# A change to a kernel

A Trainium2 kernel in Tile for eight cores. Each change is traced through the code before it is run; then its result is given, and at the end why.

## The inputs

From the reference program:

~~~python
kernel_name = 'mk_sandwich_d2_jaxref_r8_893c63'
~~~

The reference program's inputs, by name, type and shape, before any split over the cores:

~~~text
L0_attn_x: bfloat16 [4, 512, 256]
L0_attn_A_log: bfloat16 [256, 16]
L0_attn_D: bfloat16 [256]
L0_attn_W_xproj: bfloat16 [96, 256]
L0_attn_W_dt: bfloat16 [256, 64]
L0_attn_b_dt: bfloat16 [256]
L0_ffn_gamma: bfloat16 [256]
L0_ffn_beta: bfloat16 [256]
L0_ffn_weight: bfloat16 [256, 256]
L0_ffn_bias: bfloat16 [256]
L0_ffn_alpha: bfloat16 [256]
L1_attn_W_delta: bfloat16 [256, 128]
L1_attn_W_dt: bfloat16 [128, 256]
L1_attn_b_dt: bfloat16 [256]
L1_attn_W_B: bfloat16 [256, 16]
L1_attn_W_C: bfloat16 [256, 16]
L1_attn_A_log: bfloat16 [256, 16]
L1_attn_D: bfloat16 [256]
L1_ffn_gate_w: bfloat16 [16, 256]
L1_ffn_w1: bfloat16 [16, 176, 256]
L1_ffn_w2: bfloat16 [16, 256, 176]
L1_ffn_w3: bfloat16 [16, 176, 256]
L1_ffn_sw1: bfloat16 [352, 256]
L1_ffn_sw2: bfloat16 [256, 352]
L1_ffn_sw3: bfloat16 [352, 256]
~~~

## The kernel

This version passes the check below.

~~~python
from concourse import mybir
from concourse import replica_groups as rg
from concourse.masks import make_identity
F32 = mybir.dt.float32
BF = mybir.dt.bfloat16
I32 = mybir.dt.int32
HF = mybir.dt.float16
AF = mybir.ActivationFunctionType
ALU = mybir.AluOpType
ET = mybir.EngineType
EPS = 1e-5
NG = 8
SEG = 130
def input_shard_spec():
    return {}
def kernel(tc, ins, outs):
    nc = tc.nc
    V, S, P, T = nc.vector, nc.scalar, nc.gpsimd, nc.tensor
    out = outs[0]
    with (
        tc.sbuf_pool(name="const", bufs=1) as cst,
        tc.sbuf_pool(name="work", bufs=2) as wk,
        tc.psum_pool(name="big", bufs=2) as pbig,
        tc.psum_pool(name="misc", bufs=2) as pmisc,
        tc.psum_pool(name="acc", bufs=2) as pacc,
        tc.manual_schedule(),
    ):
        st_in = [[cst.tile([128, 32], HF, name=f"sti{l}{c}") for c in range(2)] for l in range(2)]
        st_out = [[cst.tile([128, 32], HF, name=f"sto{l}{c}") for c in range(2)] for l in range(2)]
        og = cst.tile([128, 8, 2, 256], BF, name="og")
        WG = [cst.tile([128, 8, 768], BF, name=f"wg{s}") for s in range(3)]
        shared = [st_in[l][c][:] for l in range(2) for c in range(2)] + [og[:]] + [w[:] for w in WG]
        xs2 = cst.tile([128, 2, 256], BF, name="xs2")
        xs = [xs2[:, c, :] for c in range(2)]
        w1n = cst.tile([128, 3, 256], BF, name="w1n")
        w3n = cst.tile([128, 3, 256], BF, name="w3n")
        w2n = cst.tile([128, 2, 384], BF, name="w2n")
        def arms(engines):
            for arm in tc.SwitchCoreId(engines, n=128):
                yield arm.logical, arm.logical % 8, arm.node_id_4
        S.preload_act_table_set("natural_log_exp_and_others")
        x_in = ins["L0_attn_x"]
        for _, r, _n in arms([ET.SP]):
            b, q = r // 2, r % 2
            nc.sync.dma_start(
                out=xs2[:], in_=x_in[b].rearrange("(c q p) d -> q p c d", c=2, q=2)[q]
            )
        def load(shape, src, name, dt=BF):
            t = cst.tile(shape, dt, name=name)
            nc.sync.dma_start(out=t[:], in_=src)
            return t
        def brow(src, name):
            return load([128, 256], src[:].unsqueeze(0).broadcast_to([128, 256]), name)
        wx = load([96, 256], ins["L0_attn_W_xproj"][:, :], "wx")
        wdt0 = load([128, 2, 64], ins["L0_attn_W_dt"][:, :].rearrange("(k p) r -> p k r", p=128), "wdt0")
        al0 = load([128, 2, 16], ins["L0_attn_A_log"][:, :].rearrange("(k p) n -> p k n", p=128), "al0")
        bd0 = load([1, 256], ins["L0_attn_b_dt"][:].unsqueeze(0), "bd0")
        al1 = load([128, 2, 16], ins["L1_attn_A_log"][:, :].rearrange("(k p) n -> p k n", p=128), "al1")
        D0 = brow(ins["L0_attn_D"], "D0")
        fw = load([128, 2, 256], ins["L0_ffn_weight"][:, :].rearrange("(k p) i -> p k i", p=128), "fw")
        gbr = cst.tile([4, 128], BF, name="gbr")
        nc.sync.dma_start(out=gbr[0:2, :], in_=ins["L0_ffn_gamma"][:].rearrange("(k p) -> k p", p=128))
        nc.sync.dma_start(out=gbr[2:4, :], in_=ins["L0_ffn_beta"][:].rearrange("(k p) -> k p", p=128))
        fbias = load([1, 256], ins["L0_ffn_bias"][:].unsqueeze(0), "fbias")
        alpha = brow(ins["L0_ffn_alpha"], "alpha")
        w1f = ins["L1_ffn_w1"][:, :, :].rearrange("e i d -> (e i) d")
        w3f = ins["L1_ffn_w3"][:, :, :].rearrange("e i d -> (e i) d")
        w2, sw1, sw2, sw3 = ins["L1_ffn_w2"], ins["L1_ffn_sw1"], ins["L1_ffn_sw2"], ins["L1_ffn_sw3"]
        for _, r, _n in arms([ET.SP]):
            j0 = r * 384
            nr = min(384, 2816 - j0)
            ns = nr // 128
            nc.sync.dma_start(out=w1n[:, 0:ns, :], in_=w1f[j0:j0 + nr, :].rearrange("(s p) d -> p s d", p=128))
            nc.sync.dma_start(out=w3n[:, 0:ns, :], in_=w3f[j0:j0 + nr, :].rearrange("(s p) d -> p s d", p=128))
            j = j0
            while j < j0 + nr:
                e = j // 176
                je = min((e + 1) * 176, j0 + nr)
                nc.sync.dma_start(
                    out=w2n[:, :, j - j0:je - j0],
                    in_=w2[e, :, j - e * 176:je - e * 176].rearrange("(k p) i -> p k i", p=128),
                )
                j = je
            if ns < 3:
                ms = (3 - ns) * 128
                nc.sync.dma_start(out=w1n[:, ns:3, :], in_=sw1[0:ms, :].rearrange("(s p) d -> p s d", p=128))
                nc.sync.dma_start(out=w3n[:, ns:3, :], in_=sw3[0:ms, :].rearrange("(s p) d -> p s d", p=128))
                nc.sync.dma_start(out=w2n[:, :, nr:384], in_=sw2[:, 0:ms].rearrange("(k p) i -> p k i", p=128))
        wdel = load([128, 2, 128], ins["L1_attn_W_delta"][:, :].rearrange("(k p) r -> p k r", p=128), "wdel")
        wdt1 = load([128, 256], ins["L1_attn_W_dt"][:, :], "wdt1")
        bd1 = load([1, 256], ins["L1_attn_b_dt"][:].unsqueeze(0), "bd1")
        wbc = cst.tile([128, 2, 32], BF, name="wbc")
        nc.sync.dma_start(out=wbc[:, :, 0:16], in_=ins["L1_attn_W_B"][:, :].rearrange("(k p) n -> p k n", p=128))
        nc.sync.dma_start(out=wbc[:, :, 16:32], in_=ins["L1_attn_W_C"][:, :].rearrange("(k p) n -> p k n", p=128))
        D1 = brow(ins["L1_attn_D"], "D1")
        gw = load([16, 256], ins["L1_ffn_gate_w"][:, :], "gw")
        s1n = load([96, 256], sw1[256:352, :], "s1n")
        s3n = load([96, 256], sw3[256:352, :], "s3n")
        s2n = load([128, 2, 96], sw2[:, 256:352].rearrange("(k p) i -> p k i", p=128), "s2n")
        idf = cst.tile([128, 128], F32, name="idf")
        idh = cst.tile([128, 128], HF, name="idh")
        idb = cst.tile([128, 128], BF, name="idb")
        epst = cst.tile([128, 2], F32, name="epst")
        P.memset(epst[:, 0:1], EPS)
        P.memset(epst[:, 1:2], EPS * EPS)
        make_identity(nc, idb[:])
        P.tensor_copy(idh[:], idb[:])
        P.tensor_copy(idf[:], idb[:])
        ones = cst.tile([1, 128], BF, name="ones")
        P.memset(ones[:], 1.0)
        zrow = cst.tile([1, 256], BF, name="zrow")
        P.memset(zrow[:], 0.0)
        NAA = 5
        aas = [cst.tile([128, NG, SEG], F32, name=f"aa{i}") for i in range(NAA)]
        bbs = [cst.tile([128, NG, SEG], HF, name=f"bb{i}") for i in range(NAA)]
        for i in range(NAA):
            P.memset(aas[i][:, :, 0:2], 0.0)
            P.memset(bbs[i][:, :, 0:1], 0.0)
        for l in range(2):
            for c in range(2):
                P.memset(st_in[l][c][:], 0.0)
        def mps(shape, dt=F32):
            return pmisc.tile(shape, dt, name="mps")
        with tc.collective(replica_groups=[list(range(8))], shared_outs=shared, sems=21) as cc:
            sst = {}
            si = 0
            for l in range(2):
                for c in range(2):
                    for g in range(4):
                        sst[l, c, g] = cc.sems[si]
                        si += 1
            s_out = cc.sems[si:si + 4]
            s_w = cc.sems[si + 4]
            for _, r, _n in arms([ET.Pool]):
                for l in range(2):
                    for c in range(2):
                        for g4 in range(4):
                            if r % 2 == 1 or c == 1:
                                cc.wait_inc(sst[l, c, g4], 16, acquire=[st_in[l][c][:, g4 * 8:(g4 + 1) * 8]])
            selE = cst.tile([16, 16, 176], HF, name="selE")
            def rstd_of(var_ap, scale=1.0, eps=0):
                r = wk.tile([128, 1], F32, name="rstd", bufs=8)
                S.activation(r[:], var_ap, AF.Ln, bias=epst[:, eps:eps + 1], scale=scale)
                S.activation(r[:], r[:], AF.Exp, scale=-0.5)
                return r
            def rstd_dve(var_ap):
                k = 0.703952253
                a = wk.tile([128, 1], F32, name="hv", bufs=4)
                b = wk.tile([128, 1], F32, name="hb", bufs=4)
                t = wk.tile([128, 1], F32, name="nt", bufs=4)
                r = wk.tile([128, 1], F32, name="rstd", bufs=8)
                V.tensor_scalar(a[:], var_ap, EPS, 1.0 / (k * k), ALU.add, ALU.mult)
                V.tensor_scalar(b[:], var_ap, EPS, 0.5, ALU.add, ALU.mult)
                V.tensor_scalar(r[:].bitcast(I32), a[:].bitcast(I32), -0.5, float(0x5F1FFFF9), ALU.mult, ALU.add)
                V.scalar_tensor_tensor(t[:], r[:], a[:], r[:], ALU.mult, ALU.mult)
                V.scalar_tensor_tensor(r[:], t[:], 2.38924456, r[:], ALU.subtract, ALU.mult)
                V.scalar_tensor_tensor(t[:], r[:], b[:], r[:], ALU.mult, ALU.mult)
                V.scalar_tensor_tensor(r[:], t[:], 1.5, r[:], ALU.subtract, ALU.mult)
                return r
            def stats(src):
                st = wk.tile([128, 6], F32, name="st", bufs=8)
                mv = wk.tile([128, 2], F32, name="mv", bufs=8)
                V.bn_stats(st[:], src)
                V.bn_aggr(mv[:], st[:])
                return mv
            def transposed(src16, name):
                ps = mps([128, 2, 128], HF)
                for k in range(2):
                    T.transpose(ps[:, k, :], src16[:, k * 128:(k + 1) * 128], idh[:])
                xT = wk.tile([128, 2, 128], HF, name=name, bufs=4)
                S.copy(xT[:], ps[:])
                return xT
            def neg_exp(al, name):
                a = cst.tile([128, 32], F32, name=name)
                S.activation(a[:], al[:].rearrange("p k n -> p (k n)"), AF.Exp)
                return a
            dg = [cst.tile([128, 32, 128], HF, name=f"dg{l}") for l in range(2)]
            wxT = cst.tile([128, 2, 96], BF, name="wxT")
            wdT0 = cst.tile([64, 256], BF, name="wdT0")
            pres = {}
            scr = [[nc.dram_tensor(f"scr{l}{c}", [24, 128], HF) for c in range(2)] for l in range(2)]
            done = 0
            def attn_pre(l, c, x):
                mv = stats(x)
                rs = rstd_of(mv[:, 1:2])
                yield (0.5, 0.9)
                xh = wk.tile([128, 256], HF, name="xh")
                V.tensor_scalar(xh[:], x, mv[:, 0:1], rs[:], ALU.subtract, ALU.mult)
                xT = transposed(xh, "xT")
                yield (0.2, 1.2)
                if l == 0:
                    ps = mps([96, 128])
                    for k in range(2):
                        T.matmul(ps[:], wxT[:, k, :], xT[:, k, :], start=(k == 0), stop=(k == 1))
                    pj = wk.tile([96, 128], HF, name="pj")
                    S.copy(pj[:], ps[:])
                    dtp, bc, base, rows = pj[0:64, :], pj[64:96, :], 64, pj[72:96, :]
                else:
                    ps = mps([128, 128])
                    for k in range(2):
                        T.matmul(ps[:], wdel[:, k, :], xT[:, k, :], start=(k == 0), stop=(k == 1))
                    dpt = wk.tile([128, 128], HF, name="dpt")
                    S.copy(dpt[:], ps[:])
                    ps2 = mps([32, 128])
                    for k in range(2):
                        T.matmul(ps2[:], wbc[:, k, :], xT[:, k, :], start=(k == 0), stop=(k == 1))
                    bct = wk.tile([32, 128], HF, name="bct")
                    S.copy(bct[:], ps2[:])
                    dtp, bc, base, rows = dpt[:], bct[:], 0, bct[8:32, :]
                yield (0.5, 0.0)
                BC = [wk.tile([128, 16, 128], HF, name=f"bc{i}") for i in range(2)]
                first = l == 0 and c == 0
                if not first:
                    nc.sync.dma_start(out=scr[l][c][:, :], in_=rows[:])
                    nc.sync.dma_start(
                        out=BC[0][:, 8:16, :], in_=scr[l][c][0:8, :].unsqueeze(0).broadcast_to([128, 8, 128])
                    )
                    nc.sync.dma_start(
                        out=BC[1][:], in_=scr[l][c][8:24, :].unsqueeze(0).broadcast_to([128, 16, 128])
                    )
                wdT = wdT0 if l == 0 else wdt1
                bd = bd0 if l == 0 else bd1
                ps = mps([128, 2, 128])
                for k in range(2):
                    T.matmul(ps[:, k, :], wdT[:, k * 128:(k + 1) * 128], dtp, start=True, stop=False)
                    T.matmul(ps[:, k, :], bd[:, k * 128:(k + 1) * 128], ones[:], start=False, stop=True)
                e = wk.tile([128, 2, 128], F32, name="sp")
                S.activation(e[:], ps[:], AF.Abs)
                S.activation(e[:], e[:], AF.Exp, scale=-1.0)
                S.activation(e[:], e[:], AF.Ln, bias=1.0)
                def bcast(i, g):
                    pb = pbig.tile([128, NG, 128], F32, name="pb")
                    for n in range(NG):
                        row = base + i * 16 + g * NG + n
                        T.matmul(
                            pb[:, n, :], idh[base:base + 32, row:row + 1].broadcast_to([32, 128]), bc,
                            start=True, stop=True,
                        )
                    S.copy(BC[i][:, g * NG:(g + 1) * NG, :], pb[:])
                bcast(0, 0)
                yield (0.0, 2.6)
                dt = wk.tile([128, 2, 128], HF, name="dt")
                V.scalar_tensor_tensor(dt[:], ps[:], 0.0, e[:], ALU.max, ALU.add)
                u = wk.tile([128, 2, 128], HF, name="u")
                V.tensor_tensor(u[:], dt[:], xT[:], ALU.mult)
                pres[l, c] = p = dict(dt=dt, u=u, B=BC[0], C=BC[1])
                p["ready"] = 1
                yield (0.5, 0.5)
                p["ready"] = 4
                p["c0"] = True
                if first:
                    bcast(0, 1)
                    bcast(1, 0)
                yield (0.0, 1.0)
                xn = wk.tile([128, 256], F32, name="xn")
                P.tensor_scalar(xn[:], x, mv[:, 0:1], rs[:], ALU.subtract, ALU.mult)
                dx = wk.tile([128, 256], F32, name="dx")
                P.tensor_tensor(dx[:], xn[:], (D0, D1)[l][:], ALU.mult)
                p["dx"] = dx
                if first:
                    bcast(1, 1)
                p["c"] = True
            yps = {}
            STG = [(0, 0), (0, 1), (1, 0), (1, 1)]
            def can_prep(i):
                p = pres.get(STG[i // 4])
                return p is not None and p.get("ready", 0) > min(i % 2, 1)
            def prep(i):
                prep_a(i)
                if i != 15:
                    prep_b(i)
            def prep_b(i):
                p = pres[STG[i // 4]]
                k, g = divmod(i % 4, 2)
                bb = bbs[i % NAA]
                (V if i in (0, 1, 8, 12) else P).tensor_tensor(
                    bb[:, :, 2:SEG],
                    p["u"][:, k, :].unsqueeze(1).broadcast_to([128, NG, 128]),
                    p["B"][:, g * NG:(g + 1) * NG, :],
                    ALU.mult,
                )
            def prep_a(i):
                l, c = STG[i // 4]
                p = pres[l, c]
                k, g = divmod(i % 4, 2)
                aa = aas[i % NAA]
                pd = pbig.tile([128, NG, 128], F32, name="pb")
                step = NG if i % 4 else NG // 2
                for n0 in range(0, NG, step):
                    for n in range(n0, n0 + step):
                        T.matmul(pd[:, n, :], dg[l][:, (i % 4) * NG + n, :], p["dt"][:, k, :], start=True, stop=True)
                    S.activation(aa[:, n0:n0 + step, 2:SEG], pd[:, n0:n0 + step, :], AF.Exp)
            def state_in(i):
                l, c = STG[i // 4]
                V.tensor_copy(
                    bbs[i % NAA][:, :, 1:2], st_in[l][c][:, (i % 4) * 8:(i % 4 + 1) * 8].unsqueeze(2)
                )
            def scan(i, h, hh):
                l, c = STG[i // 4]
                if i % 4 == 0 and h == 0:
                    yps[l, c] = yp = pacc.tile([128, 256], F32, name="yp")
                    T.matmul(yp[:], zrow[:, 0:128], zrow[:], start=True, stop=False, skip_group_check=True)
                aa, bb = aas[i % NAA], bbs[i % NAA]
                w = slice(h * NG // 2, (h + 1) * NG // 2)
                V.tensor_tensor_scan(
                    hh[:, w, :].rearrange("p n t -> p (n t)"),
                    aa[:, w, :].rearrange("p n t -> p (n t)"),
                    bb[:, w, :].rearrange("p n t -> p (n t)"),
                    0.0, ALU.mult, ALU.add,
                )
            def state_out(i, hh):
                l, c = STG[i // 4]
                w = slice(i % 4 * 8, i % 4 * 8 + 8)
                so = st_out[l][c]
                V.tensor_copy(so[:, w].unsqueeze(2), hh[:, :, SEG - 1:SEG])
                for lg, r, node in arms([ET.Pool]):
                    dc = c if r % 2 == 0 else 1
                    if r % 2 == 0 or c == 0:
                        pi = rg.get_cc_xor_peer_info(lg, 1, node_id_4=node)
                        cc.remote_dma(
                            st_in[l][dc][:, w], so[:, w],
                            remote_sem=sst[l, dc, i % 4], pid=pi.peer_pid,
                            routing_id=pi.peer_routing_id, dma_engine_mask=pi.peer_dma_mask,
                        )
            def readout(i, hh):
                l, c = STG[i // 4]
                k, g = divmod(i % 4, 2)
                yp = yps[l, c]
                hc = wk.tile([128, NG, 128], HF, name="hc", bufs=3)
                (P if i % 4 == 2 else V).tensor_tensor(hc[:], hh[:, :, 2:SEG], pres[l, c]["C"][:, g * NG:(g + 1) * NG, :], ALU.mult)
                late.append((i, yp, k, hc))
                if i % 4 == 3:
                    accumulate()
            late = []
            def finish_scans():
                l, c = STG[3]
                hh = wk.tile([128, NG, SEG], HF, name="hh", bufs=3)
                hc = wk.tile([128, NG, 128], HF, name="hc", bufs=3)
                for h in range(2):
                    scan(15, h, hh)
                    w = slice(h * NG // 2, (h + 1) * NG // 2)
                    V.tensor_tensor(
                        hc[:, w, :], hh[:, w, 2:SEG], pres[l, c]["C"][:, NG + h * NG // 2:NG + (h + 1) * NG // 2, :],
                        ALU.mult,
                    )
                    for n in range(h * NG // 2, (h + 1) * NG // 2):
                        T.matmul(
                            yps[l, c][:, 128:256], hc[:, n, :], idh[:], start=False,
                            stop=(n == NG - 1), skip_group_check=True,
                        )
                    if h:
                        state_out(15, hh)
            def accumulate():
                while late:
                    accumulate_one(*late.pop(0))
            def accumulate_one(i, yp, k, hc):
                for n in range(NG):
                    T.matmul(
                        yp[:, k * 128:(k + 1) * 128], hc[:, n, :], idh[:], start=False,
                        stop=(i % 4 == 3 and n == NG - 1), skip_group_check=True,
                    )
            def yout(l, c):
                y = wk.tile([128, 256], F32, name="y")
                V.tensor_tensor(y[:], yps[l, c][:], pres[l, c]["dx"][:], ALU.add)
                return y
            def residual(x, y_ap, name, res, outap=None, rstd=rstd_of):
                mv = stats(y_ap)
                rs = rstd(mv[:, 1:2])
                yield (0.5, 0.9) if rstd is rstd_of else (1.9, 0.0)
                t = wk.tile([128, 256], F32, name="rt")
                V.tensor_scalar(t[:], y_ap, mv[:, 0:1], rs[:], ALU.subtract, ALU.mult)
                if outap is None:
                    xo = wk.tile([128, 256], F32, name=name, bufs=1)
                    V.tensor_tensor(xo[:], t[:], x, ALU.add)
                    res[name] = xo[:]
                else:
                    V.tensor_tensor(outap, t[:], x, ALU.add)
            X = {}
            def ffn(c):
                y = yout(0, c)
                yield from residual(xs[c], y[:], f"x1_{c}", X)
                x = X[f"x1_{c}"]
                mv = stats(x)
                rs = rstd_of(mv[:, 1:2], scale=1.0 + EPS, eps=1)
                yield 1.1, 0.9
                z = wk.tile([128, 256], F32, name="z")
                V.tensor_scalar(z[:], x, mv[:, 0:1], rs[:], ALU.subtract, ALU.mult)
                ps = mps([128, 2, 128])
                for k in range(2):
                    T.transpose(ps[:, k, :], z[:, k * 128:(k + 1) * 128], idf[:])
                aT = wk.tile([128, 2, 128], BF, name="aT")
                for k in range(2):
                    S.activation(aT[:, k, :], ps[:, k, :], AF.Sign, scale=gbf[:, k:k + 1], bias=gbf[:, 2 + k:3 + k])
                yield 0.2, 2.6
                fp = mps([128, 256])
                T.matmul(fp[:], aT[:, 0, :], fwT[:, 0, :], start=True, stop=False)
                T.matmul(fp[:], aT[:, 1, :], fwT[:, 1, :], start=False, stop=False)
                T.matmul(fp[:], ones[:], fbias[:], start=False, stop=True)
                f = wk.tile([128, 256], F32, name="f")
                V.tensor_tensor(f[:], fp[:], alpha[:], ALU.mult)
                yield from residual(x, f[:], f"x2_{c}", X)
                yield from attn_pre(1, c, X[f"x2_{c}"])
            def moe(c):
                last = c == 1
                rstd = rstd_dve if last else rstd_of
                y = yout(1, c)
                yield from residual(X[f"x2_{c}"], y[:], f"x3_{c}", X, rstd=rstd)
                x = X[f"x3_{c}"]
                mv = stats(x)
                rs = rstd(mv[:, 1:2])
                yield (2.4, 0.0) if last else (1.1, 0.9)
                while done < 16:
                    yield 0.0, 0.3
                if not last:
                    S.preload_act_table_set("silu_and_others")
                xh = wk.tile([128, 256], HF, name="xh")
                V.tensor_scalar(xh[:], x, mv[:, 0:1], rs[:], ALU.subtract, ALU.mult)
                xT = transposed(xh, "xT")
                yield 0.2, 1.6
                gp = mps([128, 16])
                for k in range(2):
                    T.matmul(gp[:], xT[:, k, :], gwT[:, k, :], start=(k == 0), stop=(k == 1))
                order = [r * 3 + s for s in range(3) for r in range(8)] + [24]
                groups = [order[i:i + 4] for i in range(0, 25, 4)]
                acc = pacc.tile([128, 256], F32, name="yp")
                wr = wk.tile([128, 24, 128], BF, name="wr", bufs=2)
                pend = {}
                lag = 1 if last else 2
                def up(gi):
                    gr = groups[gi]
                    nb = len(gr)
                    R = 96 if gr[0] == 24 else 128
                    pab = pbig.tile([128, 2, 4, 128], F32, name="pb")
                    for i, j in enumerate(gr):
                        for m in range(2):
                            for k in range(2):
                                if j < 24:
                                    o = m * 256 + k * 128
                                    lh = WG[j % 3][:, j // 3, o:o + 128]
                                else:
                                    lh = sT[:, m, k, :]
                                T.matmul(pab[0:R, m, i, :], lh, xT[:, k, :], start=(k == 0), stop=(k == 1))
                    sl = wk.tile([128, 4, 128], BF, name="sl", bufs=3)
                    S.activation(sl[0:R, 0:nb, :], pab[0:R, 0, 0:nb, :], AF.Silu)
                    pend[gi] = sl, pab
                def mid(gi):
                    gr = groups[gi]
                    nb = len(gr)
                    R = 96 if gr[0] == 24 else 128
                    sl, pab = pend[gi]
                    hp = wk.tile([128, 4, 128], BF, name="hp", bufs=5)
                    V.tensor_tensor(hp[0:R, 0:nb, :], sl[0:R, 0:nb, :], pab[0:R, 1, 0:nb, :], ALU.mult)
                    pend[gi] = hp
                def gate(gi):
                    js = [j for j in groups[gi] if j < 22]
                    if js:
                        pw = mps([128, 4, 128])
                        for i, j in enumerate(js):
                            T.matmul(pw[:, i, :], sE[:, j * 128:(j + 1) * 128], wT[:], start=True, stop=True)
                        S.copy(wr[:, gi * 4:gi * 4 + len(js), :], pw[:, 0:len(js), :])
                def weigh(gi):
                    nr = sum(j < 22 for j in groups[gi])
                    hw = None
                    if nr:
                        hw = wk.tile([128, 4, 128], BF, name="hw", bufs=4)
                        (V if last else P).tensor_tensor(
                            hw[:, 0:nr, :], pend[gi][:, 0:nr, :], wr[:, gi * 4:gi * 4 + nr, :], ALU.mult
                        )
                    pend[gi] = pend[gi], hw
                nd = [0]
                def down(gi):
                    hp, hw = pend.pop(gi)
                    for i, j in enumerate(groups[gi]):
                        if j < 24:
                            src = hw if j < 22 else hp
                            lh, rh = src[:, i, :], WG[j % 3][:, j // 3, 512:768]
                        else:
                            lh, rh = hp[0:96, i, :], s2T[:]
                        T.matmul(acc[:], lh, rh, start=(nd[0] == 0), stop=(nd[0] == 24))
                        nd[0] += 1
                m8 = wk.tile([128, 8], F32, name="m8")
                V.max(m8[:], gp[:])
                nm = wk.tile([128, 1], F32, name="nm")
                V.tensor_scalar(nm[:], m8[:, 0:1], -0.5, None, ALU.mult)
                th = wk.tile([128, 16], F32, name="th")
                S.activation(th[:], gp[:], AF.Tanh, bias=nm[:], scale=0.5)
                up(0)
                yield 0.4, 1.0
                ex = wk.tile([128, 16], F32, name="ex")
                den = wk.tile([128, 16], F32, name="den")
                sm = wk.tile([128, 1], F32, name="sm")
                V.tensor_scalar(den[:], th[:], -1.0, 1.0, ALU.mult, ALU.add)
                V.reciprocal(den[:], den[:])
                V.scalar_tensor_tensor(ex[:], th[:], 1.0, den[:], ALU.add, ALU.mult)
                V.tensor_reduce(sm[:], ex[:], mybir.AxisListType.X, ALU.add)
                V.reciprocal(sm[:], sm[:])
                mk = wk.tile([128, 16], F32, name="mk")
                V.tensor_scalar(mk[:], gp[:], m8[:, 1:2], sm[:], ALU.is_ge, ALU.mult)
                w = wk.tile([128, 16], HF, name="w")
                V.tensor_tensor(w[:], ex[:], mk[:], ALU.mult)
                up(1)
                ps = mps([16, 128], HF)
                T.transpose(ps[:], w[:], idh[:])
                wT = wk.tile([16, 128], HF, name="wT")
                S.copy(wT[:], ps[:])
                sE = selE[:].rearrange("e a b -> e (a b)")
                gate(0)
                yield 0.6, 0.8
                for g in range(7):
                    mid(g)
                    if g < 6:
                        gate(g + 1)
                    if g + 2 < 7:
                        up(g + 2)
                    if g == 6 and last:
                        S.preload_act_table_set("natural_log_exp_and_others")
                    weigh(g)
                    if g >= lag:
                        down(g - lag)
                    yield 0.6 + 0.35 * last, 1.3
                for g in range(7 - lag, 7):
                    down(g)
                yield 0.0, 1.0
                yield from residual(
                    x, acc[:], None, X, outap=og[:, 0, c, :], rstd=rstd_of if last else rstd_dve
                )
                for lg, r, node in arms([ET.Pool]):
                    if r:
                        pi = rg.get_cc_xor_peer_info(lg, r, node_id_4=node)
                        cc.remote_dma(
                            og[:, r, c, :], og[:, 0, c, :], remote_sem=s_out[c * 2 + r % 2], pid=pi.peer_pid,
                            routing_id=pi.peer_routing_id, dma_engine_mask=pi.peer_dma_mask,
                        )
                    else:
                        for q in range(2):
                            tot = sum(
                                bin(rg.get_cc_xor_peer_info(lg ^ o, o, node_id_4=node).peer_dma_mask).count("1")
                                for o in range(1, 8) if o % 2 == q
                            )
                            ranks = slice(2, 8, 2) if q == 0 else slice(1, 8, 2)
                            cc.wait_inc(s_out[c * 2 + q], tot, acquire=[og[:, ranks, c, :]])
                ov = out[:, :, :].rearrange("b (c q p) d -> c q p b d", c=2, q=2)
                iv = og[:].rearrange("p (b q) c d -> c q p b d", q=2)
                for _lg, r, _node in arms([ET.SP]):
                    if r == 0:
                        for q in range(2):
                            nc.sync.dma_start(out=ov[c, q], in_=iv[c, q])
            gbf = cst.tile([128, 4], F32, name="gbf")
            fwT = cst.tile([128, 2, 256], BF, name="fwT")
            gwT = cst.tile([128, 2, 16], BF, name="gwT")
            sT = cst.tile([128, 2, 2, 96], BF, name="sT")
            s2T = cst.tile([96, 256], BF, name="s2T")
            wmy = [cst.tile([128, 768], BF, name=f"wmy{s}") for s in range(3)]
            def ffn_weights():
                ps = mps([128, 4], BF)
                T.transpose(ps[:], gbr[:], idb[0:4, 0:4])
                S.copy(gbf[:], ps[:])
                yield 0.0, 0.5
                sgs = []
                for k in range(2):
                    mv = stats(fw[:, k, :])
                    nmu = wk.tile([128, 1], F32, name="nmu")
                    V.tensor_scalar(nmu[:], mv[:, 0:1], -1.0, None, ALU.mult)
                    sg = wk.tile([128, 256], BF, name="sg")
                    S.activation(sg[:], fw[:, k, :], AF.Sign, bias=nmu[:])
                    sgs.append(sg)
                yield 1.5, 1.0
                for k in range(2):
                    ps = mps([128, 2, 128], BF)
                    for i in range(2):
                        T.transpose(ps[:, i, :], sgs[k][:, i * 128:(i + 1) * 128], idb[:])
                    S.copy(fwT[:, :, k * 128:(k + 1) * 128], ps[:])
                    yield 0.0, 1.0
            wtot = [0]
            def moe_weights(s):
                ps = mps([128, 768], BF)
                for k in range(2):
                    T.transpose(ps[:, k * 128:(k + 1) * 128], w1n[:, s, k * 128:(k + 1) * 128], idb[:])
                    T.transpose(ps[:, 256 + k * 128:256 + (k + 1) * 128], w3n[:, s, k * 128:(k + 1) * 128], idb[:])
                    T.transpose(ps[:, 512 + k * 128:512 + (k + 1) * 128], w2n[:, k, s * 128:(s + 1) * 128], idb[:])
                S.copy(wmy[s][:], ps[:])
            def moe_send(piece):
                s, f = divmod(piece, 3)
                f = slice(f * 256, f * 256 + 256)
                wtot[0] += cc.remote_dma_broadcast_einops(
                    WG[s][:, :, f], wmy[s][:, f], remote_sem=s_w, repeat="R p f -> S p R f"
                )
                if piece == 8:
                    cc.wait_inc(s_w, wtot[0], acquire=[w[:] for w in WG])
            def shared_weights():
                ps = mps([128, 2, 16], BF)
                for k in range(2):
                    T.transpose(ps[:, k, :], gw[:, k * 128:(k + 1) * 128], idb[0:16, 0:16])
                S.copy(gwT[:], ps[:])
                yield 0.0, 3.0
                ps = mps([128, 2, 2, 96], BF)
                for m, sn in enumerate((s1n, s3n)):
                    for k in range(2):
                        T.transpose(ps[:, m, k, :], sn[:, k * 128:(k + 1) * 128], idb[0:96, 0:96])
                S.copy(sT[:], ps[:])
                yield 0.0, 3.0
                ps = mps([96, 256], BF)
                for k in range(2):
                    T.transpose(ps[:, k * 128:(k + 1) * 128], s2n[:, k, :], idb[:])
                S.copy(s2T[:], ps[:])
            ps = mps([128, 2, 96], BF)
            for k in range(2):
                T.transpose(ps[:, k, :], wx[:, k * 128:(k + 1) * 128], idb[0:96, 0:96])
            p0 = attn_pre(0, 0, xs[0])
            p1 = attn_pre(0, 1, xs[1])
            next(p0)
            V.tensor_copy(wxT[:], ps[:])
            ps = mps([64, 256], BF)
            for k in range(2):
                T.transpose(ps[:, k * 128:(k + 1) * 128], wdt0[:, k, :], idb[:])
            next(p0)
            V.tensor_copy(wdT0[:], ps[:])
            A0 = neg_exp(al0, "A0")
            for n in range(8):
                V.tensor_scalar(dg[0][:, n, :], idh[:], A0[:, n:n + 1], -1.0, ALU.mult, ALU.mult)
            next(p0)
            P.tensor_copy(selE[:], idh[0:16, 0:16].unsqueeze(2).broadcast_to([16, 16, 176]))
            P.tensor_scalar(A0[:], A0[:], -1.0, 1.0, ALU.mult, ALU.mult)
            def dgs(l, g, A):
                P.tensor_tensor(
                    dg[l][:, g * 8:(g + 1) * 8, :],
                    idh[:].unsqueeze(1).broadcast_to([128, 8, 128]),
                    A[:, g * 8:(g + 1) * 8].unsqueeze(2).broadcast_to([128, 8, 128]),
                    ALU.mult,
                )
            for g in range(1, 4):
                dgs(0, g, A0)
            next(p0)
            next(p1)
            next(p0)
            prep(0)
            done = 1
            next(p0)
            A1 = cst.tile([128, 32], F32, name="A1")
            def later():
                yield 0.0, 5.0
                S.activation(A1[:], al1[:].rearrange("p k n -> p (k n)"), AF.Exp)
                P.tensor_scalar(A1[:], A1[:], -1.0, 1.0, ALU.mult, ALU.mult)
                yield 0.0, 1.0
                yield from ffn_weights()
                yield from shared_weights()
                for g in range(4):
                    dgs(1, g, A1)
                    yield 0.0, 2.5
            clk = [0.0]
            class Side:
                def __init__(self, gen):
                    self.gen, self.at, self.over = gen, clk[0], False
                def step(self):
                    clk[0] = max(clk[0], self.at)
                    got = next(self.gen, None)
                    if got is None:
                        self.over = True
                    else:
                        clk[0] += got[0]
                        self.at = clk[0] + got[1]
            sides = [Side(p0), Side(p1), Side(later())]
            todo = [lambda: Side(ffn(0)), lambda: Side(ffn(1)), lambda: Side(moe(0))]
            def more(upto):
                nonlocal done
                while done < min(16, upto) and can_prep(done):
                    prep(done)
                    done += 1
            def gap():
                moved = True
                while moved:
                    moved = False
                    for one in sides:
                        if not one.over and one.at <= clk[0]:
                            one.step()
                            moved = True
                            break
            def force():
                live = [one for one in sides if not one.over]
                min(live, key=lambda one: one.at).step()
            for i in range(16):
                ahead = i + (2 if i < 12 else 3)
                while done <= i:
                    force()
                    more(i + 1)
                if i >= 4 and i % 4 == 0:
                    sides.insert(0, todo[i // 4 - 1]())
                    sides[0].at = clk[0] + 1.0
                if i in (8, 12):
                    sides[0].step()
                if i % 4 == 0:
                    state_in(i)
                if i == 15:
                    accumulate()
                    finish_scans()
                    break
                if i == 12:
                    while not can_prep(13):
                        sides[1].step()
                    more(16)
                if i == 13:
                    prep_b(15)
                hh = wk.tile([128, NG, SEG], HF, name="hh", bufs=3)
                scan(i, 0, hh)
                clk[0] += 1.2
                if i:
                    gap()
                    more(ahead)
                scan(i, 1, hh)
                if i % 4 != 3:
                    accumulate()
                state_out(i, hh)
                if 2 <= i < 11:
                    moe_send(i - 2)
                clk[0] += 1.4
                gap()
                more(ahead)
                while "c" not in pres[STG[i // 4]] and not (i % 2 == 0 and "c0" in pres[STG[i // 4]]):
                    force()
                if i % 4 < 3:
                    state_in(i + 1)
                readout(i, hh)
                clk[0] += 0.6
                gap()
                more(ahead + 1)
                if 1 <= i < 4:
                    moe_weights(i - 1)
            sides.insert(0, Side(moe(1)))
            sides[0].step()
            while not all(one.over for one in sides):
                force()
~~~

## The check

Each version is built for the chip and then run in the instruction-level simulator with its race detector on. The run must end, and the outputs must be finite and agree with the reference within bounds. A version can fail by a data race, a semaphore race, a deadlock, NaN or inf, wrong values, a read of memory that it has not written, or a refusal by the build. The simulator fills memory that was never written with NaN and refuses most reads of bytes that still belong to an earlier tile. Tile gives a tile its slot at its first write; tiles of one tag take their slots in the order in which the code first writes them, while other ready work may be reordered; a deadlock over slots is found when the kernel is built. The race detector takes semaphore waits and drains, with what follows from them, as order. Queue order serves between TensorE's matmuls and transposes, except in the row-tile case below; on another engine it does not order a compute instruction's write after an earlier compute instruction's read, whatever the distance. It also counts as data races, when nothing orders them, two engines on one PSUM bank and 32-partition quadrant, reads included; two matmuls from different row tiles of one tiling mode into one bank and quadrant; and two Pool instructions in which different Q7 cores both read or both write the same 16 partitions, the cores being counted from each operand's start partition. A wait on an engine's compute instruction covers its earlier compute instructions. Most reads of SBUF or PSUM bytes last written under another tensor's name are refused, padding included.

## Change 1, to the kernel above

~~~diff
--- before.py
+++ after.py
@@ -327,7 +327,7 @@
                 k, g = divmod(i % 4, 2)
                 yp = yps[l, c]
                 hc = wk.tile([128, NG, 128], HF, name="hc", bufs=3)
-                (P if i % 4 == 2 else V).tensor_tensor(hc[:], hh[:, :, 2:SEG], pres[l, c]["C"][:, g * NG:(g + 1) * NG, :], ALU.mult)
+                (P if i % 4 == 2 and i != 14 else V).tensor_tensor(hc[:], hh[:, :, 2:SEG], pres[l, c]["C"][:, g * NG:(g + 1) * NG, :], ALU.mult)
                 late.append((i, yp, k, hc))
                 if i % 4 == 3:
                     accumulate()
@@ -442,11 +442,21 @@
                                 T.matmul(pab[0:R, m, i, :], lh, xT[:, k, :], start=(k == 0), stop=(k == 1))
                     sl = wk.tile([128, 4, 128], BF, name="sl", bufs=3)
                     S.activation(sl[0:R, 0:nb, :], pab[0:R, 0, 0:nb, :], AF.Silu)
-                    pend[gi] = sl, pab
+                    if last:
+                        pend[gi] = sl, pab
+                    else:
+                        hp = wk.tile([128, 4, 128], BF, name="hp", bufs=5)
+                        S.copy(hp[0:R, 0:nb, :], pab[0:R, 1, 0:nb, :])
+                        pend[gi] = sl, hp
                 def mid(gi):
                     gr = groups[gi]
                     nb = len(gr)
                     R = 96 if gr[0] == 24 else 128
+                    if not last:
+                        sl, hp = pend[gi]
+                        P.tensor_tensor(hp[0:R, 0:nb, :], sl[0:R, 0:nb, :], hp[0:R, 0:nb, :], ALU.mult)
+                        pend[gi] = hp
+                        return
                     sl, pab = pend[gi]
                     hp = wk.tile([128, 4, 128], BF, name="hp", bufs=5)
                     V.tensor_tensor(hp[0:R, 0:nb, :], sl[0:R, 0:nb, :], pab[0:R, 1, 0:nb, :], ALU.mult)
@@ -491,13 +501,12 @@
                 sm = wk.tile([128, 1], F32, name="sm")
                 V.tensor_scalar(den[:], th[:], -1.0, 1.0, ALU.mult, ALU.add)
                 V.reciprocal(den[:], den[:])
-                V.scalar_tensor_tensor(ex[:], th[:], 1.0, den[:], ALU.add, ALU.mult)
-                V.tensor_reduce(sm[:], ex[:], mybir.AxisListType.X, ALU.add)
+                mk = wk.tile([128, 16], F32, name="mk")
+                V.tensor_scalar(mk[:], gp[:], m8[:, 1:2], None, ALU.is_ge)
+                V.scalar_tensor_tensor(ex[:], th[:], 1.0, den[:], ALU.add, ALU.mult, accum_out=sm[:])
                 V.reciprocal(sm[:], sm[:])
-                mk = wk.tile([128, 16], F32, name="mk")
-                V.tensor_scalar(mk[:], gp[:], m8[:, 1:2], sm[:], ALU.is_ge, ALU.mult)
                 w = wk.tile([128, 16], HF, name="w")
-                V.tensor_tensor(w[:], ex[:], mk[:], ALU.mult)
+                V.scalar_tensor_tensor(w[:], ex[:], sm[:], mk[:], ALU.mult, ALU.mult)
                 up(1)
                 ps = mps([16, 128], HF)
                 T.transpose(ps[:], w[:], idh[:])
@@ -517,7 +526,7 @@
                     weigh(g)
                     if g >= lag:
                         down(g - lag)
-                    yield 0.6 + 0.35 * last, 1.3
+                    yield 0.95 * last, 1.3 + 0.7 * (not last)
                 for g in range(7 - lag, 7):
                     down(g)
                 yield 0.0, 1.0
~~~

### Trace

1. The hunks, in order.
 a. `readout`: the multiply for `i == 14` moves from Pool to Vector. It touches tag `hc`, SBUF only.
 b. `up`, for `moe(0)`: allocates `hp` (tag `hp`, bufs=5) and fills it by `S.copy` from `pab[.., 1, ..]` (pool `pbig`, bufs=2, two banks per tile). `pend` now holds `sl, hp`.
 c. `mid`, for `moe(0)`: a Pool multiply in place on `hp`. `moe(1)` keeps the old path, where `mid` allocates `hp`.
 d. Gate: `mk` moves up and loses its factor, `accum_out=sm[:]` replaces the reduce, and `w` is formed as `ex*sm*mk`.
 e. The loop yield becomes (0, 2.0) for `moe(0)` and stays (0.95, 1.3) for `moe(1)`.

2. Hunk a. `hh`, `C` and `hc` are SBUF tiles in HF, which Vector may read and write. `hc` still goes through `late` to the same matmuls. Closed by `late.append((i, yp, k, hc))`.

3. Hunk d. With th = tanh((g−m)/2), (1+th)/(1−th) = exp(g−m), and `sm` is its sum over 16, then the reciprocal. `w = ex*sm*mk` equals the earlier `ex*(mk*sm)`. `mk` is written from `gp` (PSUM, one tensor input) before `w` reads it, and `sm` is written by the accumulator output before `V.reciprocal(sm[:], sm[:])`. Tile's waits order both. Values hold.

4. Hunk c, engine legality. Does Pool touch PSUM? The Trainium skill's PSUM page bars it, but `sl` and `hp` are SBUF tiles and the PSUM half is taken by `S.copy`. Both operands start at partition 0, so each core keeps its own partitions; `weigh` reads `hp` on those same cores. The rows 0:R that are read are the rows written, R=96 for group 6 included. Legal.

5. Hunk b, `hp` count within `moe(0)`. Groups with every j<22 stop being read after `weigh`; only groups 3 (j=22), 5 (j=23) and 6 (j=24) last until `down`. At g=4, after `up(6)`, tiles 3, 4, 5 and 6 are live, four of five. The count alone fits.

6. Which steps of `moe(0)` and `moe(1)` interleave depends on `clk`, so it is run by hand. At i=12 `force` gives `ready` 1 and prep(12), `sides[0].step()` starts `moe(0)`, one step of `ffn(1)` gives `ready` 4, and `more(16)` sets `done` to 16. Take clk=0 after that first step, with `moe(0)` at 0.9.
 i=12: 1.2, stats step, clk 2.3, at 3.2; 3.7, xh step, clk 3.9, at 5.5; then 4.5.
 i=13: 5.7, `up(0)`, clk 6.1, at 7.1; 7.5, `up(1)`, clk 8.1, at 8.9; then 8.7.
 i=14: 9.9, g=0, at 11.9; 11.3, nothing; 11.9, g=1 or, by rounding, not yet.
 `moe(1)` then starts: clk 13.8, at 13.8.

7. The tail under `force` (smallest `at` first). Both rounding cases meet: g=1 is past, `moe(1)` makes its second step (clk 16.2), and `moe(0)` does g=2 at clk 16.2, next at 18.2. Then:
 - `moe(1)` 16.2: xh, clk 16.4, at 18.0.
 - `moe(1)` 18.0: `up(0)`, clk 18.4, at 19.4.
 - `moe(0)` 18.2: g=3, with `up(5)`, at 20.4.
 - `moe(1)` 19.4: `up(1)`, clk 20.0, at 20.8.
 - `moe(0)` 20.4: g=4, with `up(6)`, at 22.4.
 - `moe(1)` 20.8: g=0, `mid(0)`.
 With the old yields (0.6, 1.3), the same count puts `moe(0)` g=4 at 19.9 and `moe(1)` `up(0)` at 20.4, so every `up` of `moe(0)` preceded the first of `moe(1)`. The new yields change that.

8. `pbig` slots in that order. `moe(1)` `up(0)` takes one slot and keeps it until `moe(1)` `mid(0)`, since `last` keeps `pend[gi] = sl, pab`. `moe(0)` `up(5)` uses the other and frees it after its Silu and `S.copy`. `moe(1)` `up(1)` takes that one and keeps it until `moe(1)` `mid(1)`. `moe(0)` `up(6)` then needs a `pab` while both slots belong to `moe(1)`. Its matmuls must wait for `moe(1)` `mid(0)`, which stands later in the code.

9. Can `moe(1)` `mid(0)` run first? Its Vector multiply reads `sl` and `pab` of `up(0)`, which are ready, and makes the first write of a new `hp`. Tiles of one tag are first written in code order. The preceding `hp` in the code is now that of `moe(0)` group 6, first written by `S.copy(hp[0:R, 0:nb, :], pab[0:R, 1, 0:nb, :])` in `up(6)`. That copy reads the very `pab` that has no slot. The chain is: `pab` of `up(6)` waits for `moe(1)` `mid(0)`; that waits for its `hp` turn behind `hp` 6; `hp` 6 waits for `pab` of `up(6)`. It closes on itself.

10. Does another release break the cycle? `moe(1)` `mid(1)` holds the second slot, but its own `hp` comes after that of `mid(0)`. No other `pbig` tile is live: the scans and `bcast` are finished. The five `hp` buffers do not help, because order rather than count blocks. In the version before, `hp` was written only in `mid`: a `moe(1)` `pab` waited for `mid(5)` or `mid(6)` of `moe(0)`, whose `hp` stood earlier in the tag's order, so nothing cycled there.

11. Tag `sl` (3 buffers), same order. The Silu of `moe(1)` `up(1)` waits for `moe(0)` `mid(4)` on Pool, and that of `up(6)` for `mid(5)`. Both multiplies write an `hp` that already has its slot, and nothing of `moe(1)` loads Pool there. These waits resolve and add no fault.

12. Forecast. Gate arithmetic, Pool legality, `hp` count and `sl` order close. The cycle between the two `pbig` slots and the `hp` first-write order follows from fixed Python step order, so it would be met on every schedule, as a slot deadlock when the kernel is built. The remaining doubt is how strictly the order within a tag binds across engines.

Verdict before the run: it deadlocks (chance of passing: 22 in 100).

### Result

The version deadlocked.

~~~text
concourse.bass_interp.DeadlockException: Deadlock detected!
Tile pb_5328 (needed by I-5329, InstMatmult from kernel.py::442) is waiting for a slot of tag 'pb' (without tag= or offset=, a tile's tag is its name) of pool 'big' (bufs=2); all of that tag's slots are held by pb_5229, pb_5293.
If the tiles on a line above must be live at the same time, raise bufs= for their tag or give some of them another tag.
Core 0, ins I-5330, InstMatmult from kernel.py::442 deadlocked waiting for instruction I-5329, InstMatmult from kernel.py::442 to start in instruction I-5330
Core 0, ins I-5331, InstMatmult from kernel.py::442 deadlocked waiting for instruction I-5330, InstMatmult from kernel.py::442 to start in instruction I-5331
Core 0, ins I-5334, InstActivation from kernel.py::444 deadlocked waiting for instruction I-5330, InstMatmult from kernel.py::442 to complete in instruction I-5334
Core 0, ins I-5334, InstActivation from kernel.py::444 deadlocked waiting for instruction I-5332, InstMatmult from kernel.py::442 to complete in instruction I-5334
Core 0, ins I-5336, InstTensorCopy from kernel.py::449 deadlocked waiting for instruction I-5330, InstMatmult from kernel.py::442 to complete in instruction I-5336
Core 0, ins I-5336, InstTensorCopy from kernel.py::449 deadlocked waiting for instruction I-5332, InstMatmult from kernel.py::442 to complete in instruction I-5336
Core 0, ins I-5336, InstTensorCopy from kernel.py::449 deadlocked waiting for instruction I-5334, InstActivation from kernel.py::444 to start in instruction I-5336
Core 0, ins I-5339, InstMatmult from kernel.py::489 deadlocked waiting for instruction I-5332, Ins
~~~

## Trying a fix

Step 9 found it. I-5329 to I-5332 are the four matmuls of `up(6)` in `moe(0)`, I-5334 its Silu, I-5336 its `S.copy` into `hp`. pb_5229 and pb_5293 are likely those of `moe(1)`. `moe(0)` needs its own `hp` tag; other lines of the message are cut.

~~~diff
--- before.py
+++ after.py
@@ -446,5 +446,5 @@
                         pend[gi] = sl, pab
                     else:
-                        hp = wk.tile([128, 4, 128], BF, name="hp", bufs=5)
+                        hp = wk.tile([128, 4, 128], BF, name="hq", bufs=4)
                         S.copy(hp[0:R, 0:nb, :], pab[0:R, 1, 0:nb, :])
                         pend[gi] = sl, hp
@@ -459,5 +459,5 @@
                         return
                     sl, pab = pend[gi]
-                    hp = wk.tile([128, 4, 128], BF, name="hp", bufs=5)
+                    hp = wk.tile([128, 4, 128], BF, name="hp", bufs=3)
                     V.tensor_tensor(hp[0:R, 0:nb, :], sl[0:R, 0:nb, :], pab[0:R, 1, 0:nb, :], ALU.mult)
                     pend[gi] = hp
~~~

`mid(0)` of `moe(1)` no longer queues behind group 6, so it frees a `pb` slot and an `sl` slot. `moe(0)` holds at most groups 3, 4, 5 and 6 in `hq`, four of four; `moe(1)` holds two of three `hp`. The tags grow from 5 to 7 KiB per partition; SBUF totals about 205 KiB, under 208. Risks left are the accumulator's reduction in `accum_out` and the extra BF rounding, both hidden by the deadlock. Chance of passing: 82 in 100.

The patched version passed the check.

The run confirms that separate tags end the deadlock, and that the slot counts, the SBUF total, the `accum_out` sum and the added BF rounding pass together; no hunk was tested alone, and the patched version was not run on a chip. It cures the fault, keeps the whole change and adds no order. It gives up 2 KiB per partition and the shared pool of five slots. `sl` stays shared without a cycle.

## Why change 1 failed

The rule that decides is the check's: tiles of one tag are first written in the order in which the code writes them, whichever generator the tile belongs to. A free buffer does not lift it. The message names only `pb`, so the `hp` link is traced, not printed.

In the kernel before, both generators first wrote `hp` in `mid`, and `mid` of groups 5 and 6 of `moe(0)` stood ahead of group 0 of `moe(1)`.

On a chip. The build stops while the instructions are being ordered, so no program exists and nothing reaches a chip.

The trace in hindsight. The forecast was right. Step 9 decided it, resting on the interleaving in steps 6 to 8, and these steps hold.

The instruction ids fit the order of step 7: from 5229 to 5293 there is room for `up(0)`, g=3 and the start of the next step of `moe(1)`, and from 5293 to 5328 for `up(1)`, `gate(0)` and the start of g=4. The result, and the pass of the patched version with `hp` and `hq` apart, settle the doubt in step 12 over whether the order within a tag binds across engines.

To carry over. When a change moves a tag's first write to another stage, or changes how generators that share the tag interleave, list the first writes of that tag beside those of the scarce PSUM tag. Check that no PSUM slot's release waits for a first write queued behind one that needs that slot.
